# A change to a kernel

A Trainium2 kernel in raw Bass. Each change is traced through the code before it is run; then its result is given, and at the end why.

## The inputs

From the reference program:

~~~python
kernel_name = 'mk_hybrid_d1_jaxref_r8_7be352'
~~~

The reference program's inputs, by name, type and shape:

~~~text
L0_attn_a_x: float32 [2, 512, 256]
L0_attn_a_qkv: float32 [256, 768]
L0_attn_a_o_proj: float32 [256, 256]
L0_attn_a_gamma: float32 [256]
L0_attn_a_beta: float32 [256]
L0_attn_b_D_param: float32 [256]
L0_attn_b_log_dt: float32 [256]
L0_attn_b_A_real_log: float32 [256, 8]
L0_attn_b_A_imag: float32 [256, 8]
L0_attn_b_C_re: float32 [256, 8]
L0_attn_b_C_im: float32 [256, 8]
L0_ffn_gate_w: float32 [256, 768]
L0_ffn_up_w: float32 [256, 768]
L0_ffn_down_w: float32 [768, 256]
L0_ffn_gate_scale: float32 [768]
L0_ffn_up_scale: float32 [768]
L0_ffn_down_scale: float32 [256]
~~~

## The kernel

This version passes the check below. Parts that the changes do not touch are left out, as marked.

~~~python
from contextlib import ExitStack
import numpy as np
import concourse.bass as bass
from concourse import mybir
F32 = mybir.dt.float32
F16 = mybir.dt.float16
BF16 = mybir.dt.bfloat16
U32 = mybir.dt.uint32
I32 = mybir.dt.int32
ALU = mybir.AluOpType
ACT = mybir.ActivationFunctionType
AX_X = mybir.AxisListType.X
# ... lines 13 to 24 left out
def hybrid_layer(nc, x, qkv, o_proj, gamma, beta, d_param, log_dt, a_real_log, a_imag, c_re, c_im,
                 gate_w, up_w, down_w, gate_scale, up_scale, down_scale, out):
    B, S, H = x.shape
    KEY = qkv.shape[1] // 3
    I = gate_w.shape[1]
    N = a_imag.shape[1]
    T = S // P
    C = H // P
    M = I // P
    K = B * T
    HN = C * N
    assert KEY == H and C == 2 and T == 4 and B == 2 and H * 2 == 512
    ctx = ExitStack()
    with ctx:
        def sb(name, shape, dt=F32):
            return ctx.enter_context(nc.sbuf_tensor(name, shape, dt))
        def sem(name):
            return ctx.enter_context(nc.semaphore(name))
# ... lines 43 to 46 left out
        x3 = x_plus
        x4 = x_in
        normed = sb("normed", [P, K, H])
# ... lines 50 to 56 left out
        xn_cols = sb("xn_cols", [P, B, C, S])
        g_cols = sb("g_cols", [P, B, C, S])
        v_rows = sb("v_rows", [P, B, T, H])
# ... lines 60 to 74 left out
        beyond = sb("beyond", [P, 4])
        down_scale_all = sb("down_scale_all", [P, H])
# ... lines 77 to 90 left out
        mean_var = sb("mean_var", [P, 4, K, 2])
        var_eps = sb("var_eps", [P, 5, K])
        rstd = sb("rstd", [P, 5, K])
        one_rstd = sb("one_rstd", [P, K])
        std = sb("std", [P, K])
        mean_rstd = sb("mean_rstd", [P, 4, K])
        neg_mean_rstd = sb("neg_mean_rstd", [P, 4, K])
# ... lines 98 to 100 left out
        h_head = sb("h_head", [P, C, S], F16)
        h_tail = sb("h_tail", [P, C, S], F16)
        silu_table = sb("silu_table", [P, 1])
        gated = sb("gated", [P, 2, S])
        FUSED = 4
        fused = sb("fused", [P, FUSED, S])
        f_head = sb("f_head", [P, M, S], F16)
        f_tail = sb("f_tail", [P, M, S], F16)
        s4d_in = sb("s4d_in", [P, 4, HN])
        e_in = sb("e_in", [P, HN + C])
        s4d = sb("s4d", [P, 40, HN + C])
        two_k = sb("two_k", [P, HN + C], I32)
        taps = sb("taps", [P, 2, C])
        taps_all = sb("taps_all", [P, 2, H])
        x_lag = sb("x_lag", [P, T, H])
        psum = ctx.enter_context(nc.psum_tensor("psum", [P, 8, 512], F32))
        x_loaded = [sem(f"x_loaded{n}") for n in range(K // 2)]
        q_loaded, k_loaded, v_loaded, wo_loaded = sem("q_loaded"), sem("k_loaded"), sem("v_loaded"), sem("wo_loaded")
        params_loaded, scales_loaded = sem("params_loaded"), sem("scales_loaded")
        a_loaded, c_loaded = sem("a_loaded"), sem("c_loaded")
        angle_ready, omega_loaded = sem("angle_ready"), sem("omega_loaded")
        w_loaded = [sem("gate_loaded"), sem("up_loaded"), sem("down_loaded")]
        down_scale_loaded = sem("down_scale_loaded")
        taps_spread, taps_loaded, out_stored = sem("taps_spread"), sem("taps_loaded"), sem("out_stored")
        pool_step = sem("pool_step")
        ident_ready, consts_ready = sem("ident_ready"), sem("consts_ready")
        params_turned, params_ready = sem("params_turned"), sem("params_ready")
        scales_turned, scales_ready = sem("scales_turned"), sem("scales_ready")
        dve_step = sem("dve_step")
# ... lines 130 to 136 stand in the diff
        wqk_made, wvo_made, wqk_ready, wvo_ready = sem("wqk_made"), sem("wvo_made"), sem("wqk_ready"), sem("wvo_ready")
        g_made, g_by_act, g_by_dve = sem("g_made"), sem("g_by_act"), sem("g_by_dve")
        v_made, v_by_act, v_by_dve = sem("v_made"), sem("v_by_act"), sem("v_by_dve")
        x_plus_ready = sem("x_plus_ready")
        scores_made, max_ready, probs_ready = sem("scores_made"), sem("max_ready"), sem("probs_ready")
        probs_turned, probs_cols_ready = sem("probs_turned"), sem("probs_cols_ready")
        attn_made, x1_ready = sem("attn_made"), sem("x1_ready")
        squares_ready, norms_made, norms_read = sem("squares_ready"), sem("norms_made"), sem("norms_read")
        x_plus_scales_ready = sem("x_plus_scales_ready")
        beyond_ready, beyond_summed, beyond_read = sem("beyond_ready"), sem("beyond_summed"), sem("beyond_read")
        fit_ready, bound_squared, bound_ready = sem("fit_ready"), sem("bound_squared"), sem("bound_ready")
        grid_ready, gate_up_ready, down_ready = sem("grid_ready"), sem("gate_up_ready"), sem("down_ready")
        down_rounded = sem("down_rounded")
        h_ready = [sem("h_first_ready"), sem("h_second_ready")]
        h_turned, h_head_ready, h_tail_ready = sem("h_turned"), sem("h_head_ready"), sem("h_tail_ready")
        gate_made, up_made, gated_ready = sem("gate_made"), sem("up_made"), sem("gated_ready")
        fused_ready, f_head_ready = sem("fused_ready"), sem("f_head_ready")
        f_tail_by_pool, f_tail_by_dve = sem("f_tail_by_pool"), sem("f_tail_by_dve")
# ... lines 155 to 162 stand in the diff
        BANK_V = [[2, 3], [4, 5]]
        BANK_S, BANK_PT, BANK_O = [6, 7], [2, 3], [0, 1]
        raws = (gate_raw, up_raw, down_raw)
        I_ALL = slice(0, C * I)
        def flat(tensor):
            return tensor[:].rearrange("p c n -> p (c n)")
        lifted = (flat(x2)[:, I_ALL], flat(scaled_down)[:, I_ALL], flat(down_raw))
        BANK_H, BANK_GATE, BANK_UP, BANK_DOWN = [4, 5], [6, 2], [7, 3], [0, 1]
        x_tiles = x.rearrange("b (t p) h -> p (b t) h", p=P)
        out_tiles = out.rearrange("b (t p) h -> p (b t) h", p=P)
        tile_of = [(b, t) for b in range(B) for t in range(T)]
        BANK_LAST = BANK_DOWN + BANK_H
        def down_columns(n, t):
            if n == 2 * B - 1:
                return psum[:, BANK_LAST[t], 0:H]
            return psum[:, BANK_DOWN[t // 2], H * (t % 2):H * (t % 2) + H]
        HALVES = (slice(0, S // 2), slice(S // 2, S))
        def parts_of(n, m):
            return enumerate(HALVES) if n == 2 * B - 1 and m == M - 1 else [(0, slice(0, S))]
        block = ctx.enter_context(nc.Block())
        @block.sync
        def _(sp):
            def load_x(n):
                sp.dma_start(x_in[:, 2 * n:2 * n + 2, :], x_tiles[:, 2 * n:2 * n + 2, :]).then_inc(x_loaded[n], 16)
            def load_chunks(to, array, loaded):
                sp.dma_start(to, array.rearrange("(c p) n -> p c n", p=P)).then_inc(loaded, 16)
            def load_rows(to, vectors, loaded):
                at = 0
                for vector in vectors:
# ... lines 192 to 207 left out
            sp.dma_start(down_scale_all[:], down_scale.partition_broadcast(P)).then_inc(down_scale_loaded, 16)
            def store(tiles):
                sp.dma_start(out_tiles[:, tiles, :], x4[:, tiles, :]).then_inc(out_stored, 16)
# ... lines 211 to 215 left out
            store(slice(T, T + 2))
            sp.wait_ge(x4_by_pool, T + 2)
            store(slice(T + 2, T + 3))
            sp.wait_ge(out_stored, 16 * (K // 2 + 1))
        @block.gpsimd
        def _(pool):
            count = [0]
            def step(ins):
                count[0] += 1
                ins.then_inc(pool_step, 1)
                pool.wait_ge(pool_step, count[0])
            step(pool.memset(ident[:], 0.0))
            pool.affine_select(out=ident[:], in_=ident[:], compare_op=ALU.not_equal, fill=1.0, base=0,
                               pattern=[[-1, P]], channel_multiplier=1).then_inc(ident_ready, 1)
            step(pool.memset(neg_half[:], -0.5))
            def load_s4d(n, array, loaded):
                pool.dma_start(s4d_in[:, n, :].rearrange("p (c n) -> p c n", c=C),
                               array.rearrange("(c p) n -> p c n", p=P)).then_inc(loaded, 16)
            def inverse_std(n, k, count=1, twice=False, negative_mean=False, with_std=False):
                pool.wait_ge(stats_ready[n], k + count)
                factor, eps = (1.0 + EPS, EPS * EPS) if twice else (1.0, EPS)
                mark(pool.tensor_scalar(var_eps[:, n, k:k + count], mean_var[:, n, k:k + count, 1], factor, eps, ALU.mult, ALU.add))
                if negative_mean:
                    mark(pool.tensor_scalar(mean_rstd[:, n, k:k + count], mean_var[:, n, k:k + count, 0], -1.0, 1.0,
                                            ALU.mult, ALU.mult))
                settle()
                power = pool.tensor_tensor(rstd[:, n, k:k + count], var_eps[:, n, k:k + count], neg_half[:, 0:count], ALU.pow)
                power.then_inc(rstd_ready[n], count)
# ... lines 244 to 254 stand in the diff
            def settle():
                pool.wait_ge(pool_step, count[0])
            at = lambda n: s4d[:, n, 0:HN]
            omega, cr, ci, decay = s4d_in[:, 1, :], s4d_in[:, 2, :], s4d_in[:, 3, :], at(7)
            def product(n, left, right, op=ALU.mult):
                mark(pool.tensor_tensor(at(n), left, right, op))
            def taps_begin():
                pool.wait_ge(c_loaded, 32)
                pool.wait_ge(magnitude_ready, 1)
                pool.wait_ge(trig_out, 1)
                product(17, at(14), at(16))
                product(19, at(12), at(12))
                settle()
                mark(pool.tensor_scalar(at(18), at(17), 1.0, 1.0, ALU.add, ALU.mult))
                mark(pool.tensor_scalar(at(19), at(19), -2.0, 1.0, ALU.mult, ALU.mult))
                settle()
                product(22, at(18), at(11))
                settle()
                product(20, at(18), at(19))
                product(24, ci, at(22))
                settle()
                product(21, at(20), at(17), ALU.add)
                product(23, cr, at(22))
                settle()
                product(25, cr, at(21))
                product(26, ci, at(21))
                mark(pool.tensor_scalar(at(35), at(21), 1.0, 1.0, ALU.add, ALU.mult))
                settle()
            def taps_middle():
                product(25, at(25), at(24), ALU.subtract)
                product(26, at(23), at(26), ALU.add)
# ... lines 286 to 292 left out
                product(34, at(33), at(34), ALU.add)
# ... lines 294 to 300 left out
                product(37, at(35), at(36), ALU.add)
                settle()
            def taps_end():
                parts = [s4d[:, n, 0:HN].rearrange("p (c n) -> p c n", c=C) for n in (33, 37)]
                width = N
                while width > 1:
                    width //= 2
                    for part in parts:
                        mark(pool.tensor_tensor(part[:, :, 0:width], part[:, :, 0:width], part[:, :, width:2 * width], ALU.add))
# ... lines 310 to 312 left out
                pool.tensor_tensor(taps[:, 0, :], s4d[:, 38, 0:C], d_params, ALU.add)
                pool.tensor_scalar(taps[:, 1, :], parts[1][:, :, 0], 2.0, 1.0, ALU.mult, ALU.mult).then_inc(taps_ready, 1)
            def constants():
# ... lines 316 to 320 left out
                step(pool.memset(mask[:], 0.0))
# ... lines 322 to 324 left out
            def x_plus_scales():
                step(pool.tensor_scalar(var_eps[:, 4, :], mean_var[:, 0, :, 1], EPS, 1.0, ALU.add, ALU.mult))
                step(pool.tensor_tensor(rstd[:, 4, :], var_eps[:, 4, :], neg_half[:], ALU.pow))
                pool.tensor_scalar(one_rstd[:], rstd[:, 4, :], 1.0, 1.0, ALU.add, ALU.mult)
                step(pool.tensor_tensor(mean_rstd[:, 0, :], mean_var[:, 0, :, 0], rstd[:, 4, :], ALU.mult))
                pool.tensor_scalar(neg_x_plus[:], mean_rstd[:, 0, :], -1.0, 1.0, ALU.mult,
                                   ALU.mult).then_inc(x_plus_scales_ready, 1)
            pieces = [slice(S * n, S * n + S) for n in range(C * I // S)]
            def round_weight(w, rounded, ready):
                pool.wait_ge(grid_ready, w + 1)
                for part in pieces:
                    mark(pool.tensor_tensor(lifted[w][:, part], flat(raws[w])[:, part], grid[w][:, part], ALU.add))
# ... lines 337 to 340 left out
            def angle_squares():
# ... lines 342 to 345 left out
                pool.tensor_scalar(at(15), at(10), -1.0, 1.0, ALU.mult, ALU.add)
                mark(pool.tensor_scalar(at(14), at(10), 2.0, 1.0, ALU.mult, ALU.mult))
                settle()
                pool.tensor_tensor(at(28), at(27), at(28), ALU.add).then_inc(angle_ready, 1)
# ... lines 350 to 357 left out
            inverse_std(1, 0, 2, negative_mean=True)
            taps_begin()
            pool.wait_ge(bound_squared, 1)
            pool.tensor_tensor(bound[:, 4, :], bound[:, 3, :], pos_half[:], ALU.pow).then_inc(bound_ready, 1)
            inverse_std(1, 2, 2, negative_mean=True)
            pool.wait_ge(fit_ready, 1)
            pool.wait_ge(down_rounded, 2)
            for m in range(M):
                pool.tensor_scalar(down16[:, m, :], down_q[:, m, :], bound[:, 6, m:m + 1], 1.0, ALU.mult,
                                   ALU.mult).then_inc(down_ready, 1)
            inverse_std(1, T, 2, negative_mean=True)
            taps_middle()
            inverse_std(1, T + 2, 2, negative_mean=True)
            taps_end()
            def tail(n, m):
                pool.wait_ge(f_head_ready, M * n + m + 1)
                pool.tensor_tensor(f_tail[:, m, :], fused[:, m % FUSED, :], f_head[:, m, :],
                                   ALU.subtract).then_inc(f_tail_by_pool, 1)
            def residual(n, new, old, tiles, ready):
                for k in tiles:
                    pool.wait_ge(down_read, K * n + k + 1)
                    pool.tensor_tensor(new[:, k, :], scaled_down[:, k, :], old[:, k, :], ALU.add).then_inc(ready, 1)
            def lag_tap(t):
                pool.wait_ge(taps_loaded, 1)
                pool.wait_ge(z2_ready, t + 1)
                pool.tensor_tensor(x_lag[:, t, :], normed[:, t, :], taps_all[:, 1, :], ALU.mult).then_inc(lag_ready, 1)
            for n in range(2 * B):
                first = T * (n - 1)
                if n in (1, 2):
# ... lines 387 to 399 stand in the diff
                    if n == 3:
                        pool.wait_ge(mean_back, T)
                        residual(1, x4, x3, range(T), x4_by_pool)
                    tail(n, POOL_TAILS[n][1])
                    tail(n, POOL_TAILS[n][2])
            pool.wait_ge(mean_back, T + 2)
            residual(1, x4, x3, (T, T + 2), x4_by_pool)
        @block.scalar
        def _(act):
            def turned(w):
                act.wait_ge(w_turned_pe, w + 1)
                act.activation(w_turned[:, w, :, :].rearrange("p c n -> p (c n)"), psum[:, BANK_WT[w], :],
                               ACT.Copy).then_inc(w_turned_ready, 1)
            def xn_chunk(b):
                act.wait_ge(params_ready, 1)
                act.wait_ge(z_turned, C * b + 1)
                act.activation(xn_cols[:, b, 0, :], psum[:, BANK_Z[b][0], :], ACT.Identity, scale=gammas[:, 0:1],
                               bias=betas[:, 0:1]).then_inc(xn_by_act, 1)
            def g_part(b):
                act.wait_ge(g_made, C * b + 1)
                act.activation(g_cols[:, b, 0, :], psum[:, BANK_G[b][0], :], ACT.Copy,
                               scale=float(KEY) ** -0.5).then_inc(g_by_act, 1)
            def v_part(b):
                act.wait_ge(v_made, 2 * b + 1)
                act.activation(v_rows[:, b, 0:2, :].rearrange("p t n -> p (t n)"), psum[:, BANK_V[b][0], :],
                               ACT.Copy).then_inc(v_by_act, 1)
            act.dma_start(e_in[:, 0:HN].rearrange("p (c n) -> p c n", c=C),
                          a_real_log.rearrange("(c p) n -> p c n", p=P)).then_inc(a_loaded, 16)
            with nc.allow_non_contiguous_dma(reason="256 time steps, one per partition"):
# ... lines 429 to 439 left out
            for k in range(T, K):
                act.wait_ge(shift_ready[0], k - T + 1)
                act.activation(normed[:, k, :], x_in[:, k, :], ACT.Identity, scale=rstd[:, 0, k:k + 1],
                               bias=neg_mean_rstd[:, 0, k:k + 1]).then_inc(z_by_act, 1)
# ... lines 444 to 461 left out
            def normalise(n, k, source):
                t = k % T
                act.wait_ge(shift_ready[n], k + 1)
                act.activation(h_rows[:, k % T, :], source[:, k, :], ACT.Identity, scale=rstd[:, n, k:k + 1],
                               bias=neg_mean_rstd[:, n, k:k + 1]).then_inc(h_ready[t // 2], 1)
# ... lines 467 to 508 left out
                               scale=gate_scales[:, m:m + 1]).then_inc(gated_ready, 1)
            def head(n, m):
                for part, cols in parts_of(n, m):
                    act.wait_ge(fused_ready, M * n + m + part + 1)
                    act.activation(f_head[:, m, cols], fused[:, m % FUSED, cols], ACT.Copy).then_inc(f_head_ready, 1)
            def copy_taps():
                act.wait_ge(taps_spread, 1)
                act.activation(taps_all[:].rearrange("p k h -> p (k h)"), psum[:, BANK_H[0], :],
                               ACT.Copy).then_inc(taps_loaded, 1)
            def z_rows(k):
                act.wait_ge(shift_ready[2], k + 1)
                act.activation(normed[:, k, :], x2[:, k, :], ACT.Identity, scale=rstd[:, 2, k:k + 1],
                               bias=neg_mean_rstd[:, 2, k:k + 1]).then_inc(z2_ready, 1)
            def put_mean_back(k):
                act.activation(x3[:, k, :], x3[:, k, :], ACT.Identity, scale=1.0,
                               bias=mean_var[:, 2, k, 0:1]).then_inc(mean_back, 1)
            for n in range(2 * B):
                tiles = range(T * (n - 1), T * n)
                if n >= 1:
                    copy_h(n, 1)
                gate(n, 0)
                gate(n, 1)
                head(n, 0)
                gate(n, 2)
                head(n, 1)
                if n == 0:
                    for k in (T, T + 1):
                        normalise(1, k, x1)
                if n in (1, 2):
# ... lines 538 to 543 stand in the diff
                if n in (1, 2):
                    z_rows(tiles[2])
                    z_rows(tiles[3])
                head(n, 2)
                if n == 0:
                    for k in (T + 2, T + 3):
                        normalise(1, k, x1)
                gate(n, 4)
                if n == 3:
                    put_mean_back(T)
                    put_mean_back(T + 2)
                head(n, 3)
                if n in (1, 2):
                    normalise(3, tiles[0], x3)
                    normalise(3, tiles[1], x3)
                if n == 0:
                    copy_taps()
                gate(n, 5)
                head(n, 4)
                if n < 3:
                    copy_h(n + 1, 0)
                if n in (1, 2):
                    normalise(3, tiles[2], x3)
                    normalise(3, tiles[3], x3)
                head(n, 5)
            act.wait_ge(x4_by_dve, 2)
            act.dma_start(out_tiles[:, K - 1, :], x4[:, K - 1, :]).then_inc(out_stored, 16)
        @block.vector
        def _(dve):
            count = [0]
            def step(ins):
                count[0] += 1
                ins.then_inc(dve_step, 1)
                dve.wait_ge(dve_step, count[0])
            def mark(ins):
                count[0] += 1
                ins.then_inc(dve_step, 1)
            def settle():
                dve.wait_ge(dve_step, count[0])
            def tile_stats(n, tiles, source):
                for k in tiles:
                    mark(dve.bn_stats(stats[:, n, k, :], source[:, k, :]))
                settle()
                for k in tiles:
                    dve.bn_aggr(mean_var[:, n, k, :], stats[:, n, k, :]).then_inc(stats_ready[n], 1)
            def normalise(tiles):
                for k in tiles:
                    dve.wait_ge(rstd_ready[0], k + 1)
                    dve.tensor_scalar(normed[:, k, :], x_in[:, k, :], mean_var[:, 0, k, 0:1], rstd[:, 0, k:k + 1],
# ... lines 593 to 596 left out
            def xn_chunk(b):
                dve.wait_ge(params_ready, 1)
                dve.wait_ge(z_turned, C * b + 2)
                dve.tensor_scalar(xn_cols[:, b, 1, :], psum[:, BANK_Z[b][1], :], gammas[:, 1:2], betas[:, 1:2],
                                  ALU.mult, ALU.add).then_inc(xn_by_dve, 1)
# ... lines 602 to 611 left out
            def exp_reduce():
                dve.wait_ge(a_loaded, 32)
                step(dve.tensor_scalar(st(0, W2), e_in[:], LOG2E, ROUND, ALU.mult, ALU.add))
                step(dve.tensor_scalar(st(0, W2), st(0, W2), -ROUND, None, ALU.add))
                step(dve.scalar_tensor_tensor(out=st(1, W2), in0=st(0, W2), scalar=-LN2_HI, in1=e_in[:], op0=ALU.mult, op1=ALU.add))
                step(dve.scalar_tensor_tensor(out=st(2, W2), in0=st(0, W2), scalar=-LN2_LO, in1=st(1, W2), op0=ALU.mult, op1=ALU.add))
                step(dve.tensor_scalar(st(4, W2), st(0, W2), -127.0, 128.0, ALU.max, ALU.min))
                dve.tensor_scalar(two_k[:], st(4, W2), 127.0, 2.0**23, ALU.add, ALU.mult).then_inc(tanh_in, 1)
            def exp_finish():
                dve.wait_ge(tanh_in, 1)
                dve.wait_ge(tanh_out, 1)
                step(dve.tensor_scalar(st(4, W2), st(3, W2), -1.0, 1.0, ALU.mult, ALU.add))
                step(dve.reciprocal(st(5, W2), st(4, W2)))
                step(dve.scalar_tensor_tensor(out=st(6, W2), in0=st(3, W2), scalar=1.0, in1=st(5, W2), op0=ALU.add, op1=ALU.mult))
                step(dve.tensor_tensor(st(7, W2), st(6, W2), two_k[:].bitcast(F32), ALU.mult))
# ... lines 627 to 634 left out
            def reduce_angle():
                step(dve.tensor_scalar(st(14), st(13), 1.0 / (2.0 * np.pi), ROUND, ALU.mult, ALU.add))
                step(dve.tensor_scalar(st(14), st(14), -ROUND, None, ALU.add))
                for part in TWO_PI:
                    step(dve.scalar_tensor_tensor(out=st(13), in0=st(14), scalar=-part, in1=st(13), op0=ALU.mult, op1=ALU.add))
# ... lines 640 to 643 left out
                dve.reciprocal(st(29), st(28)).then_inc(magnitude_ready, 1)
            def grid_begin(w):
                dve.wait_ge(w_loaded[w], 16)
                mark(dve.tensor_scalar(grid[w][:].bitcast(U32), flat(raws[w]).bitcast(U32), 0x7F800000, None, ALU.bitwise_and))
            def grid_end(w):
                settle()
                dve.tensor_scalar(grid[w][:], grid[w][:], 2.0**-6, 1.5 * 2.0**20, ALU.max, ALU.mult).then_inc(grid_ready, 1)
            halves = [slice(M * H // 2 * n, M * H // 2 * (n + 1)) for n in range(2)]
            def lift_down(half):
                dve.wait_ge(grid_ready, 3)
                part = halves[half]
                mark(dve.tensor_tensor(flat(down_raw)[:, part], flat(down_raw)[:, part], grid[2][:, part], ALU.add))
            def lower_down(half):
                settle()
                part = halves[half]
                dve.tensor_tensor(flat(down_q)[:, part], flat(down_raw)[:, part], grid[2][:, part],
                                  ALU.subtract).then_inc(down_rounded, 1)
            def largest_weight(w):
                rounded = (gate16, up16, down_q)[w]
                mark(dve.tensor_reduce(largest[:, w:w + 1], flat(rounded), AX_X, ALU.max, apply_absolute_value=True))
            def mark_beyond():
                settle()
                step(dve.tensor_reduce(largest[:, 3:4], largest[:, 0:3], AX_X, ALU.max))
                dve.tensor_scalar(beyond[:, 0:1], largest[:, 3:4], FP8_LARGEST, None, ALU.is_gt).then_inc(beyond_ready, 1)
            def void_beyond():
                dve.wait_ge(beyond_summed, 1)
                dve.tensor_scalar(beyond[:, 1:2], psum[:, BANK_H[0], 0:1], 0.0, 3e38, ALU.is_gt,
                                  ALU.mult).then_inc(beyond_read, 1)
# ... lines 672 to 678 stand in the diff
                dve.tensor_scalar(bound[:, 1, :], psum[:, BANK_NORMS, M:2 * M], 2.26, 5e-4, ALU.mult,
                                  ALU.add).then_inc(norms_read, 1)
            def bound_gate_up():
                dve.wait_ge(norms_read, 1)
                dve.wait_ge(scales_ready, 1)
                mark(dve.tensor_tensor(bound[:, 2, :], gate_scales, up_scales, ALU.mult))
                settle()
                mark(dve.tensor_tensor(bound[:, 2, :], bound[:, 2, :], bound[:, 2, :], ALU.mult))
                mark(dve.tensor_tensor(bound[:, 1, :], bound[:, 1, :], bound[:, 0, :], ALU.mult))
                settle()
                dve.scalar_tensor_tensor(out=bound[:, 3, :], in0=bound[:, 1, :], scalar=65536.0, in1=bound[:, 2, :],
                                         op0=ALU.mult, op1=ALU.mult).then_inc(bound_squared, 1)
            def fit_powers():
                dve.wait_ge(bound_ready, 1)
                step(dve.tensor_scalar(bound[:, 5, :].bitcast(U32), bound[:, 4, :].bitcast(U32), 0x7F800000, None, ALU.bitwise_and))
                step(dve.tensor_scalar(bound[:, 6, :], bound[:, 5, :], 2.0**-80, 2.0**-14, ALU.max, ALU.mult))
                step(dve.reciprocal(bound[:, 7, :], bound[:, 6, :]))
                dve.tensor_tensor(up_scales_fit[:], up_scales, bound[:, 7, :], ALU.mult).then_inc(fit_ready, 1)
            def h_tails(n, half):
                dve.wait_ge(h_head_ready, 2 * n + half + 1)
                dve.tensor_tensor(h_tail[:, :, HALVES[half]], psum[:, BANK_H[half], :].rearrange("p (c s) -> p c s", c=C),
                                  h_head[:, :, HALVES[half]], ALU.subtract).then_inc(h_tail_ready, 1)
            def row_max(k):
                dve.wait_ge(scores_made, k + 1)
                dve.tensor_reduce(neg_max[:, k:k + 1], psum[:, BANK_S[k % 2], 0:P * (k % T + 1)], AX_X, ALU.max,
                                  negate=True).then_inc(max_ready, 1)
            def attention_out(k):
                dve.wait_ge(probs_ready, k + 1)
                step(dve.reciprocal(inv_sum[:, k:k + 1], row_sum[:, k:k + 1]))
                dve.wait_ge(attn_made, k + 1)
                dve.wait_ge(x_plus_ready, k + 1)
                dve.scalar_tensor_tensor(out=x1[:, k, :], in0=psum[:, BANK_O[k % 2], 0:H], scalar=inv_sum[:, k:k + 1],
                                         in1=x_plus[:, k, :], op0=ALU.mult, op1=ALU.add).then_inc(x1_ready, 1)
# ... lines 712 to 753 left out
            attention_out(K - 2)
            h_tails(0, 0)
            h_tails(0, 1)
            attention_out(K - 1)
            dve.wait_ge(down_scale_loaded, 16)
            dve.wait_ge(gate_up_ready, 2)
            dve.wait_ge(down_rounded, 2)
            def ffn_scale(j):
                k, t = j % K, j % T
                dve.wait_ge(down_made, j // 2 + 1 if j < 3 * T else 3 * T // 2 + j % T + 1)
                dve.tensor_tensor(scaled_down[:, k, :], down_columns(j // T, t), down_scale_all[:], ALU.mult).then_inc(down_read, 1)
            def x2_stats(tiles):
                dve.wait_ge(x2_ready, tiles[-1] + 1)
                tile_stats(2, tiles, x2)
            def x3_stats(tiles):
                dve.wait_ge(x3_ready, tiles[-1] + 1)
                tile_stats(3, tiles, x3)
            def convolve(tiles):
                dve.wait_ge(taps_loaded, 1)
                for k in tiles:
                    dve.wait_ge(std_ready, k + 1)
                    dve.wait_ge(z2_ready, k + 1)
                    ins = dve.scalar_tensor_tensor(out=x3[:, k, :], in0=taps_all[:, 0, :], scalar=std[:, k:k + 1],
                                                   in1=normed[:, k, :], op0=ALU.add, op1=ALU.mult)
                    if k < T:
                        ins.then_inc(x3_ready, 1)
                    else:
                        mark(ins)
                if tiles[0] < T:
# ... lines 783 to 796 stand in the diff
                                             op0=ALU.mult, op1=ALU.mult).then_inc(fused_ready, 1)
            def tail(n, m):
                for part, cols in parts_of(n, m):
                    dve.wait_ge(f_head_ready, M * n + m + part + 1)
                    dve.tensor_tensor(f_tail[:, m, cols], fused[:, m % FUSED, cols], f_head[:, m, cols],
                                      ALU.subtract).then_inc(f_tail_by_dve, 1)
# ... lines 803 to 819 stand in the diff
                    tail(n, 0)
                    convolve(first)
                    x3_stats(first)
# ... lines 823 to 831 stand in the diff
                for m in range(M):
                    if n == 0 or m > 0:
# ... lines 834 to 839 stand in the diff
                        tail(n, m)
                    if n == 0 and m in POOL_TAILS[0]:
                        largest_weight(POOL_TAILS[0].index(m))
                if n == 0:
# ... lines 844 to 849 stand in the diff
            for t in (0, 1):
                ffn_scale(3 * T + t)
            add_x3(1)
            for t in (2, 3):
                ffn_scale(3 * T + t)
            add_x3(3)
        @block.tensor
        def _(pe):
            def column(bank, start, width):
                return psum[:, bank, start:start + width]
            pe.wait_ge(ident_ready, 1)
            def warm_up(times):
                for n in range(times):
                    pe.transpose(column(BANK_NORMS, 0, P), ident[:], ident[:])
            warm_up(WARM_UP)
            def turn_w(w, loaded):
                pe.wait_ge(loaded, 16)
                for kc in range(C):
                    for c in range(C):
                        last = pe.transpose(column(BANK_WT[w], kc * H + c * P, P),
                                            qkv_sb[:, c, w * KEY + kc * P:w * KEY + kc * P + P], ident[:])
                last.then_inc(w_turned_pe, 1)
            def fold(bank, left, right):
                for c in range(C):
                    for kc in range(C):
                        last = pe.matmul(column(bank, c * H, H), w_turned[:, left, kc, c * P:c * P + P], right(kc),
                                         start=(kc == 0), stop=(kc == C - 1))
                return last
            def turn_z(b, tiles=range(T)):
                for t in tiles:
                    pe.wait_ge(z_by_act if b else z_ready, t + 1)
                    for c in range(C):
                        turned = pe.transpose(column(BANK_Z[b][c], t * P, P), normed[:, T * b + t, c * P:c * P + P], ident[:])
# ... lines 883 to 963 left out
            def turn_h(n, half, first=False):
                pe.wait_ge(h_ready[half], n * 2 + 2)
                if not first:
# ... lines 967 to 990 left out
            turn_h(0, 0, first=True)
            turn_probs(K - 1)
            attend(K - 2)
            turn_h(0, 1, first=True)
            attend(K - 1)
            pe.wait_ge(gate_up_ready, 2)
            def gate_up(n, m):
                for w, banks, made, read in ((gate16, BANK_GATE, gate_made, gated_ready), (up16, BANK_UP, up_made, fused_ready)):
                    if m >= 2:
                        pe.wait_ge(read, n * M + (m - 1))
                    for part, ready in ((h_head, h_head_ready), (h_tail, h_tail_ready)):
                        for c in range(C):
                            if m == 0 and w is gate16 and c == 0:
                                pe.wait_ge(ready, 2 * n + 2)
                            last = pe.matmul(column(banks[m % 2], 0, S), w[:, c, m * P:m * P + P], part[:, c, :],
                                             start=(part is h_head and c == 0), stop=(part is h_tail and c == C - 1))
                    last.then_inc(made, 1)
            def gate_up_half(n, m, half):
                cols = HALVES[half]
                if half == 0:
                    pe.wait_ge(gated_ready, (n - 1) * M + (m + 5))
                    pe.wait_ge(fused_ready, (n - 1) * M + (m + 5))
                for part, ready in ((h_head, h_head_ready), (h_tail, h_tail_ready)):
                    pe.wait_ge(ready, 2 * n + (half + 1))
                    for w, banks, made in ((gate16, BANK_GATE, gate_made), (up16, BANK_UP, up_made)):
                        for c in range(C):
                            last = pe.matmul(column(banks[m % 2], cols.start, S // 2), w[:, c, m * P:m * P + P],
                                             part[:, c, cols], start=(part is h_head and c == 0),
                                             stop=(part is h_tail and c == C - 1), skip_group_check=True)
                        if half == 1 and part is h_tail:
                            last.then_inc(made, 1)
# ... lines 1022 to 1030 stand in the diff
                for t in tiles:
                    for part in (f_head, f_tail):
                        last = pe.matmul(down_columns(n, t), part[:, m, t * P:t * P + P], down16[:, m, :],
                                         start=(m == 0 and (t % 2 == 0 or n == 2 * B - 1) and part is f_head),
                                         stop=(m == M - 1 and part is f_tail), skip_group_check=True)
                    if m == M - 1 and (t % 2 or n == 2 * B - 1):
                        last.then_inc(down_made, 1)
            def spread_taps():
                pe.wait_ge(taps_ready, 1)
                for k in range(2):
                    for c in range(C):
                        last = pe.matmul(column(BANK_H[0], k * H + c * P, P), taps[:, k, c:c + 1].to_broadcast([P, P]),
# ... lines 1043 to 1049 stand in the diff
                        gate_up_half(n, m, 1)
                    else:
                        gate_up(n, m)
                    if n == 0 and m == 4:
                        spread_taps()
                    if n == 3 and m == 0:
                        pe.wait_ge(beyond_ready, 1)
                        pe.matmul(column(BANK_H[0], 0, 1), ones[:], beyond[:, 0:1], start=True,
                                  stop=True).then_inc(beyond_summed, 1)
                    if m >= LAG:
                        down(n, m - LAG)
            for n in range(2 * B):
                ffn_pass(n)
                if n == 2 * B - 1:
                    break
                if n == 0:
                    pe.wait_ge(taps_loaded, 1)
                turn_h(n + 1, 0)
                down(n, M - 3)
                for m in HALVED[n + 1]:
                    gate_up_half(n + 1, m, 0)
                turn_h(n + 1, 1)
                down(n, M - 2)
                down(n, M - 1)
            down(2 * B - 1, M - 3)
            for t in range(T):
                for m in (M - 2, M - 1):
                    down(2 * B - 1, m, (t,))
_INS = ['x', 'qkv', 'o_proj', 'gamma', 'beta', 'd_param', 'log_dt', 'a_real_log', 'a_imag', 'c_re', 'c_im',
# ... lines 1079 to 1097 left out
~~~

## The check

Each version is built for the chip and then run in the instruction-level simulator with its race detector on. The run must end, and the outputs must be finite and agree with the reference within bounds. A version can fail by a data race, a semaphore race, a deadlock, NaN or inf, wrong values, a read of memory that it has not written, or a refusal by the build. The simulator fills memory that was never written with NaN and refuses most reads of bytes that still belong to an earlier tile.

## Change 1, to the kernel above

~~~diff
--- before.py
+++ after.py
@@ -130,7 +130,9 @@
         stats_ready = [sem(f"stats_ready{n}") for n in range(4)]
         rstd_ready = [sem(f"rstd_ready{n}") for n in range(4)]
         shift_ready = [sem(f"shift_ready{n}") for n in range(4)]
+        means_voided = sem("means_voided")
         std_ready, z2_ready, mean_back = sem("std_ready"), sem("z2_ready"), sem("mean_back")
+        first_lag_ready = sem("first_lag_ready")
         z_ready, z_by_act, z_turned = sem("z_ready"), sem("z_by_act"), sem("z_turned")
         xn_by_act, xn_by_dve = sem("xn_by_act"), sem("xn_by_dve")
         w_turned_pe, w_turned_ready = sem("w_turned_pe"), sem("w_turned_ready")
@@ -155,8 +157,10 @@
         down_made, down_read = sem("down_made"), sem("down_read")
         x2_ready, x3_ready, lag_ready, x4_by_pool, x4_by_dve = sem("x2_ready"), sem("x3_ready"), sem("lag_ready"), sem("x4_by_pool"), sem("x4_by_dve")
         tanh_in, tanh_out, trig_in, trig_out, magnitude_ready, taps_ready = sem("tanh_in"), sem("tanh_out"), sem("trig_in"), sem("trig_out"), sem("magnitude_ready"), sem("taps_ready")
-        POOL_TAILS = [(1, 3, 4), (1, 2, 4), (1, 2, 4), (1, 3, 4)]
+        POOL_TAILS = [(1, 3, 4), (1, 4), (1, 2, 4), (1, 3, 4)]
         DVE_TAILS = [tuple(m for m in range(M) if m not in tiles) for tiles in POOL_TAILS]
+        def tail_count(tails, n, m):
+            return sum(len(tiles) for tiles in tails[:n]) + tails[n].index(m) + 1
         BANK_WT, BANK_WQK, BANK_WVO, BANK_PARAMS, BANK_SCALES, BANK_NORMS = [4, 5, 3], 2, 3, 7, 4, 5
         BANK_Z = [[0, 1], [4, 5]]
         BANK_G = [[6, 7], [0, 1]]
@@ -244,11 +248,11 @@
                 if not negative_mean:
                     return
                 pool.wait_ge(rstd_ready[n], k + count)
+                pool.tensor_tensor(neg_mean_rstd[:, n, k:k + count], mean_rstd[:, n, k:k + count],
+                                   rstd[:, n, k:k + count], ALU.mult).then_inc(shift_ready[n], count)
                 if with_std:
                     pool.tensor_tensor(std[:, k:k + count], var_eps[:, n, k:k + count], rstd[:, n, k:k + count],
                                        ALU.mult).then_inc(std_ready, count)
-                pool.tensor_tensor(neg_mean_rstd[:, n, k:k + count], mean_rstd[:, n, k:k + count],
-                                   rstd[:, n, k:k + count], ALU.mult).then_inc(shift_ready[n], count)
             def mark(ins):
                 count[0] += 1
                 ins.then_inc(pool_step, 1)
@@ -387,13 +391,17 @@
                     residual(0, x2, x1, range(first, first + T), x2_ready)
                     inverse_std(2, first, 2, negative_mean=True, with_std=True)
                     inverse_std(2, first + 2, 2, negative_mean=True, with_std=True)
+                    if n == 2:
+                        pool.wait_ge(x3_ready, first + 2)
                     tail(n, POOL_TAILS[n][0])
                     inverse_std(3, first, 2, negative_mean=True)
-                    tail(n, POOL_TAILS[n][1])
+                    if n == 2:
+                        pool.wait_ge(x3_ready, first + 4)
+                        tail(n, 2)
                     inverse_std(3, first + 2, 2, negative_mean=True)
-                    tail(n, POOL_TAILS[n][2])
+                    tail(n, 4)
                     if n == 1:
-                        for t in range(T):
+                        for t in range(1, T):
                             lag_tap(t)
                 else:
                     tail(n, POOL_TAILS[n][0])
@@ -538,6 +546,7 @@
                     z_rows(tiles[0])
                     z_rows(tiles[1])
                 if n == 3:
+                    act.wait_ge(means_voided, 1)
                     for k in range(T):
                         put_mean_back(k)
                 gate(n, 3)
@@ -672,7 +681,7 @@
                 dve.wait_ge(beyond_read, 1)
                 step(dve.tensor_scalar(beyond[:, 2:3], beyond[:, 1:2], 3e38, None, ALU.mult))
                 step(dve.tensor_tensor(beyond[:, 3:4], beyond[:, 2:3], beyond[:, 2:3], ALU.subtract))
-                step(dve.tensor_scalar(down_scale_all[:], down_scale_all[:], beyond[:, 3:4], None, ALU.add))
+                dve.tensor_scalar(mean_var[:, 2, :, 0], mean_var[:, 2, :, 0], beyond[:, 3:4], None, ALU.add).then_inc(means_voided, 1)
             def read_norms():
                 dve.wait_ge(norms_made, 1)
                 mark(dve.tensor_scalar(bound[:, 0, :], psum[:, BANK_NORMS, 0:M], 2.26, 5e-4, ALU.mult, ALU.add))
@@ -783,14 +792,21 @@
                     return
                 settle()
                 for k in tiles:
-                    dve.wait_ge(lag_ready, k - T + 1)
-                    dve.tensor_tensor(x3[:, k, :], x3[:, k, :], x_lag[:, k - T, :], ALU.add).then_inc(x3_ready, 1)
+                    if k == T:
+                        dve.wait_ge(first_lag_ready, 1)
+                    else:
+                        dve.wait_ge(lag_ready, k - T)
+                    dve.scalar_tensor_tensor(out=x3[:, k, :], in0=x_lag[:, k - T, :], scalar=1.0, in1=x3[:, k, :],
+                                             op0=ALU.mult, op1=ALU.add).then_inc(x3_ready, 1)
+            def first_lag_tap():
+                dve.wait_ge(z2_ready, 1)
+                dve.tensor_tensor(x_lag[:, 0, :], normed[:, 0, :], taps_all[:, 1, :], ALU.mult).then_inc(first_lag_ready, 1)
             def fuse(n, m):
                 i = M * n + m
                 dve.wait_ge(gated_ready, i + 1)
                 dve.wait_ge(up_made, i + 1)
                 if m - FUSED in POOL_TAILS[n]:
-                    dve.wait_ge(f_tail_by_pool, M // 2 * n + POOL_TAILS[n].index(m - FUSED) + 1)
+                    dve.wait_ge(f_tail_by_pool, tail_count(POOL_TAILS, n, m - FUSED))
                 for _, cols in parts_of(n, m):
                     dve.scalar_tensor_tensor(out=fused[:, m % FUSED, cols], in0=psum[:, BANK_UP[m % 2], cols],
                                              scalar=up_scales_fit[:, m:m + 1], in1=gated[:, m % 2, cols],
@@ -803,17 +819,16 @@
             for n in range(2 * B):
                 if n >= 1:
                     h_tails(n, 1)
-                if n == 3:
-                    fuse(n, 0)
-                    void_beyond()
                 if n >= 1:
                     for j in range(T * (n - 1), T * n):
                         ffn_scale(j)
+                if n == 3:
+                    fuse(n, 0)
                 if n in (1, 2):
                     tiles = list(range(T * (n - 1), T * n))
                     first, second = tiles[:2], tiles[2:]
+                    x2_stats(first)
                     fuse(n, 0)
-                    x2_stats(first)
                     x2_stats(second)
                     fuse(n, 1)
                     fuse(n, 2)
@@ -823,9 +838,13 @@
                     fuse(n, 3)
                     convolve(second)
                     x3_stats(second)
+                    if n == 1:
+                        tail(n, 2)
                     fuse(n, 4)
                     tail(n, 3)
                     fuse(n, 5)
+                    if n == 1:
+                        first_lag_tap()
                     h_tails(n + 1, 0)
                     tail(n, 5)
                     continue
@@ -834,6 +853,7 @@
                         fuse(n, m)
                     if n == 3 and m == 1:
                         tail(n, 0)
+                        void_beyond()
                     if n == 0 and m == M - 1:
                         h_tails(1, 0)
                     if m in DVE_TAILS[n] and (n == 0 or m > 0):
@@ -844,6 +864,7 @@
                     mark_beyond()
             def add_x3(t):
                 k = T + t
+                dve.wait_ge(means_voided, 1)
                 dve.wait_ge(down_read, K + k + 1)
                 dve.scalar_tensor_tensor(out=x4[:, k, :], in0=scaled_down[:, k, :], scalar=mean_var[:, 2, k, 0:1],
                                          in1=x3[:, k, :], op0=ALU.add, op1=ALU.add).then_inc(x4_by_dve, 1)
@@ -1022,9 +1043,9 @@
             def down(n, m, tiles=range(T)):
                 later = 1 if n == 2 * B - 1 and m == M - 1 and tiles[0] >= T // 2 else 0
                 if m in POOL_TAILS[n]:
-                    pe.wait_ge(f_tail_by_pool, n * (M // 2) + (POOL_TAILS[n].index(m) + 1))
+                    pe.wait_ge(f_tail_by_pool, tail_count(POOL_TAILS, n, m))
                 else:
-                    pe.wait_ge(f_tail_by_dve, n * (M // 2) + (DVE_TAILS[n].index(m) + 1 + later))
+                    pe.wait_ge(f_tail_by_dve, tail_count(DVE_TAILS, n, m) + later)
                 pe.wait_ge(down_ready, m + 1)
                 if n == 0 and m == 0:
                     pe.wait_ge(x1_ready, K)
@@ -1043,7 +1064,7 @@
                                          ident[:], start=True, stop=True)
                 last.then_inc(taps_spread, 1)
             LAG = 3
-            HALVED = [(), (0,), (0,), (0, 1)]
+            HALVED = [(), (), (), (0, 1)]
             def ffn_pass(n):
                 for m in range(M):
                     if m in HALVED[n]:
~~~

### Trace

1. The diff, hunk by hunk.
 - New semaphores `means_voided` and `first_lag_ready`.
 - `POOL_TAILS[1]` becomes `(1, 4)`, so `DVE_TAILS[1]` is (0, 2, 3, 5). `tail_count` is new.
 - `inverse_std`: `neg_mean_rstd` is issued before `std`.
 - Pool loop: waits on `x3_ready` in pass 2, tail 2 only in pass 2, `lag_tap` only for t = 1..3.
 - ACT: `act.wait_ge(means_voided, 1)` before `put_mean_back`.
 - `void_beyond` now writes `mean_var[:, 2, :, 0]`, not `down_scale_all`.
 - `convolve`: lag counts change and `scalar_tensor_tensor` is used; `first_lag_tap` writes `x_lag[:, 0, :]`.
 - `fuse` and `down` wait on `tail_count`.
 - DVE loop: `fuse(3, 0)` comes after `ffn_scale`, `x2_stats(first)` before `fuse(n, 0)`, new `tail(1, 2)`, and `void_beyond()` moves to after `tail(3, 0)`.
 - `add_x3` waits on `means_voided`.
 - `HALVED[1]` and `HALVED[2]` become empty.

2. Tail counts. Pool tails per pass are 3, 2, 3, 3; DVE tails are 3, 4, 3, 3. `tail_count(POOL_TAILS, 1, 4)` = 3+1+1 = 5; `tail_count(DVE_TAILS, 3, 0)` = 3+4+3+0+1 = 11. Pool issue order is 1, 4 in pass 1 and 1, 2, 4 in pass 2. DVE issue order in pass 1 is 0, 2, 3, 5. Both match the tuples. In pass 3 the split tile m=5 makes two increments, which `later` covers. The counts agree.

3. Do the fused slots still have their guard? `fuse(1, 5)` writes slot 1 and waits for Pool tail 1. `fuse(1, 4)` writes slot 0 after the DVE's own tail 0, with the `settle()` of `x3_stats` between. `fuse(2, 2)` reuses slot 2, read by `tail(1, 2)` on the same DVE, with the `settle()` of `x2_stats` between. `fuse(n+1, 0)` reuses slot 0, read by Pool tail (n, 4); it waits on `up_made`, and PE reaches that increment after `down(n, 4)` has waited for the Pool tail. Closed.

4. Empty `HALVED` in passes 1 and 2. `gate_up(n, 0)` has no `read` wait for m < 2 and overwrites banks 6 and 7, last read by gate and fuse (n-1, 4); m=1 overwrites banks 2 and 3, read by gate and fuse (n-1, 5). PE ran `down(n, M - 1)` of the previous pass first, which waits for DVE tail 5; that tail needs `f_head` 5, which needs `fused_ready` for fuse 5, after `gated_ready` 5. The h operands wait at 2n+2. Closed.

5. Lag taps. `first_lag_tap` waits on `z2_ready` 1, and `taps_all` was already awaited by `convolve` in pass 1. In pass 2, k=4 waits on `first_lag_ready`, and k=5, 6, 7 wait on `lag_ready` 1, 2, 3, which Pool increments for t=1, 2, 3. `x_lag` rows match. The Vector engine's operands are three SBUF tensors at partition 0 at most; legal.

6. New Pool waits in pass 2: `x3_ready` ≥ 6, then ≥ 8. The first follows `convolve` of tiles 4 and 5, which needs `std_ready`, `z2_ready` and lag counts, none of which needs Pool work behind that wait. Tiles 6 and 7 need `z_rows` after `gate(2, 3)` and DVE `fuse(2, 3)`; neither needs Pool tail 1 or 2 of that pass. PE stops at `down(2, 1)` only after `gate_up(2, 4)`. No cycle. In `inverse_std` both products read values already settled, so their order does not matter.

7. Pass 3 DVE. `ffn_scale(8..11)` needs `down_made` 5 and 6, made by `down(2, 5)` before PE enters pass 3. PE's halved gate work needs `h_tails(3, 0)`, issued in pass 2. No cycle. ACT waits for `means_voided` after `head(3, 1)`; the voiding needs `fuse(3, 1)`, `head(3, 0)` and `beyond_summed`, all available earlier. No cycle. `mean_var[:, 2, :, 0]` is read later only by `put_mean_back` and `add_x3`, both behind `means_voided`.

8. The moved `void_beyond`. It reads PSUM: `psum[:, BANK_H[0], 0:1]`, bank 4, column 0. PE wrote it at n=3, m=0 with `beyond_summed`. The next writer is `down_columns(3, t)`, which returns `psum[:, BANK_LAST[t], 0:H]` with `BANK_LAST` = [0, 1, 4, 5]. So `down(3, 0)` at t=2 writes bank 4, columns 0 to 255, with `start` true. What keeps this write behind the read?

9. The old order was `fuse(3, 0)`, `void_beyond()`, `ffn_scale`, ..., `tail(3, 0)`. `down(3, 0)` waits for `tail(3, 0)`, and the DVE had waited on `beyond_read` before it issued that tail, so the read was finished. The new order is `fuse(3, 1)`, `tail(3, 0)`, `void_beyond()`, `fuse(3, 2)`. PE's wait is `f_tail_by_dve` ≥ 11, met by `tail(3, 0)` alone, before the bank-4 read is even issued.

10. Does another PE wait cover it? At m=3 PE runs `gate_up(3, 3)`, which waits `gated_ready` and `fused_ready` ≥ 18+2 = 20. Those are gate (3, 1) and fuse (3, 1), both ahead of the voiding. `down_ready` is old. ACT's `means_voided` wait sits before `gate(3, 3)`, whose result `gate_up(3, 3)` and `down(3, 0)` do not need. `beyond_read` and `means_voided` appear in no PE wait in the printed pass-3 path; the head of `down` is in the diff and leads straight to its matmul loop. `gate_up(3, 4)` would wait for fuse (3, 2), but it is issued after `down(3, 0)`.

11. So the DVE read of bank 4 and the PE write of it are unordered. The t=0 and t=1 matmuls, four of them, give a delay in time but no order. The Trainium skill's PSUM page says TensorE writing and VectorE reading one bank and quadrant together is a collision, and asks for a semaphore guard by bank and quadrant. Here the bytes also overlap: column 0 would be replaced by a partial down product.

12. Weighing. Counts, slot reuse, lag handover and waits close; no deadlock is found. The one fault is the missing order between `void_beyond`'s read of bank 4 and `down(3, 0)` at t=2. It is a missing edge on every schedule, so a race detector should report it even if the small read wins in time. The forecast is a data race on PSUM bank 4; the remaining doubt is whether the detector judges by order or by observed overlap.

Verdict before the run: it fails with a data race (chance of passing: 10 in 100).

### Result

The version failed with a data race.

~~~text
PsumBankConflict: PSUM bank conflict (core 0): PE WRITE(psum) and the earlier DVE READ(psum) both use PSUM bank 4, partitions 0-31, and nothing orders them: the earlier instruction is DVE instruction #211 and engine PE is only synchronized with DVE instructions through #210.
Prior Instruction I-1095 : DVE TensorScalarPtr wait:S[beyond_summed]>=1 out=[dt.float32@beyond_set+1:[[4, 128], [1, 1]]] in=[dt.float32@psum_set+2048:[[4096, 128], [1, 1]], 0, 300000000000000000000000000000000000000] op0=AluOpType.is_gt reverse0=False op1=AluOpType.mult reverse1=False apply_transpose=False is_tensor_scalar_addr=False is_scalar_tensor_tensor=False is_tensor_tensor_scan=False negate_second_output=False  update:S[beyond_read]++1
Current Instruction I-1862 :  PE Matmult out=[dt.float32@psum_set+2048:[[4096, 128], [1, 256]]] in=[dt.bfloat16@down16_set:[[1536, 128], [1, 256]], dt.float16@f_head_set+256:[[3072, 128], [1, 128]]] start_tensor_calc=True stop_tensor_calc=False tile_size=(128, 128) tile_position=(0, 0) 
~~~

## Trying a fix

Steps 8 to 11 found this fault. DVE #211, I-1095, is the `beyond_summed` read of bank 4; PE I-1862 is `down(3, 0)` at t=2, ordered only through #210, `tail(3, 0)`. PE needs its own wait on `beyond_read`.

~~~diff
--- before.py
+++ after.py
@@ -1050,4 +1050,6 @@
                 if n == 0 and m == 0:
                     pe.wait_ge(x1_ready, K)
+                if n == 3 and m == 0:
+                    pe.wait_ge(beyond_read, 1)
                 for t in tiles:
                     for part in (f_head, f_tail):
~~~

The single increment of `beyond_read` comes from the bank 4 read, so every matmul of `down(3, 0)` now follows it. The voiding needs fuse (3, 1), `tail(3, 0)` and `beyond_summed`, all fed by PE work issued before the wait, so no cycle arises. No count changes. The main risk is a second fault that the first one hid, in the moved tail, the lag handover or left-out lines. Chance of passing: 88 in 100.

The patched version passed the check.

The pass confirms that the one added wait orders the bank 4 read before `down(3, 0)`, with no deadlock; the patched version was not run on a chip. The patch cures the fault and keeps the whole change. The wait is placed wider than needed: the t=0 and t=1 matmuls write banks 0 and 1 and need no such wait. Issuing `void_beyond()` before `tail(n, 0)` in pass 3 would also order the read.

## Why change 1 failed

The rule is in the Trainium skill's PSUM page: a TensorE write and a VectorE read of the same bank and quadrant need an order. Before the change, `void_beyond()` preceded `tail(3, 0)` on the DVE and contained `dve.wait_ge(beyond_read, 1)`, so PE's wait for that tail covered the read.

A chip is exposed too: the page gives an error and wrong data for an overlapping access, and a late read would take a partial down product for the flag sum. Whether they overlap in a given run depends on timing.

The trace in hindsight. The forecast of a data race was right, and steps 8 to 10 decided it. Recounted: `gate_up(3, 3)` waits for 20, met by fuse (3, 1), and `gate_up(3, 4)` comes after `down(3, 0)`.

The result settles step 12's doubt: the detector judges by order. The patched version, differing from the failing one only by the added wait, supports the closures of steps 2 to 7 as far as the simulator checks them.

To carry over. When a PSUM read is moved later on its engine, find the next access to that bank and quadrant by another engine. Check that its waits, directly or through other engines, still place it after the read's completion; include banks that change use in the last pass.
